# A change to a kernel

A Trainium2 kernel in raw Bass. Each change is traced through the code before it is run; then its result is given, and at the end why.

## The inputs

From the reference program:

~~~python
kernel_name = 'mk_conv_preact_d1_conv_nchw256_r2_33fb9d'
_drawn_inputs = setup_inputs
def setup_inputs(seed: int=0):
    np.random.seed(seed)
    _w = jnp.asarray
    def _rec_inputs():
        import jax
        import jax.numpy as jnp
        _gk = jax.random.key(seed)
        x = -0.0003929 + 0.9999 * jax.random.normal(jax.random.fold_in(_gk, 1), (32, 128, 32, 32), jnp.float32)
        return x
    x = _rec_inputs()
    def _L0_conv_setup():
        import jax, jax.numpy as jnp
        import numpy as np
        KERNEL = 3
        PAD = KERNEL // 2
        def cal_wfft_ortho(weight, n, cout, cin):
            nf = n // 2 + 1
            vfft = jnp.fft.rfft2(weight, s=(n, n), norm='ortho')
            vfft = jnp.transpose(vfft, (2, 3, 0, 1))
            vH = jnp.conj(jnp.swapaxes(vfft, -1, -2))
            wfft = vH @ vfft
            perturb_ratio = 1e-05
            eps = jnp.mean(jnp.diagonal(wfft, axis1=-2, axis2=-1), axis=-1) * perturb_ratio
            m = wfft.shape[-1]
            wfft = wfft + eps[..., None, None] * jnp.eye(m, dtype=wfft.dtype)
            N = vfft.shape[-2]
            I = jnp.eye(N, dtype=wfft.dtype)
            ortho = I - 2.0 * (vfft @ jnp.linalg.solve(wfft, vH))
            ortho = ortho[:, :, :cout, :cin]
            return ortho.reshape(n * nf, cout, cin)
        key = jax.random.key(seed)
        k1, k2, k3 = jax.random.split(key, 3)
        B, C, H = (32, 128, 32)
        x = jax.random.normal(k1, (B, C, H, H), dtype=jnp.float32)
        weight = jax.random.normal(k2, (C, C - 1, KERNEL, KERNEL), dtype=jnp.float32) * 0.05
        bias = jax.random.normal(k3, (C,), dtype=jnp.float32) * 0.01
        return {'x': x, 'weight': weight, 'bias': bias}
    _L0_conv_all = _L0_conv_setup()
    _L0_conv_in = {k: v for k, v in _L0_conv_all.items() if k in ('weight', 'bias')}
    del _L0_conv_all
    return {'x': x, 'L0_conv_weight': _L0_conv_in['weight'], 'L0_conv_bias': _L0_conv_in['bias']}
def setup_inputs(seed=0):
    import zlib
    import numpy as np
    out = dict(_drawn_inputs(seed))
    spreads = {}
    factors = {}
    for name, (base, spread) in spreads.items():
        noise = np.random.default_rng([zlib.crc32(name.encode()), seed]).standard_normal(out[name].shape)
        drawn = base * np.exp(spread * noise) if base else spread * noise
        out[name] = jnp.asarray(drawn.astype(out[name].dtype))
    for name, factor in factors.items():
        out[name] = (out[name] * factor).astype(out[name].dtype)
    return out
~~~

## The kernel

This version passes the check below. Parts that the changes do not touch are left out, as marked.

~~~python
import numpy as np
import concourse.bass as bass
from concourse import mybir
from contextlib import ExitStack
F32 = mybir.dt.float32
I32 = mybir.dt.int32
ALU = mybir.AluOpType
ACT = mybir.ActivationFunctionType
AX = mybir.AxisListType
P = 128
NB, C, CI, H = 32, 128, 127, 32
HW = H * H
N = H + 2
BATCHES, QUADS, G = 5, 29, 4
FB = QUADS * G
NF = BATCHES * 2 * FB
B = 16
NP = C // B
COLS = C + NB
HALF = NB // 2
ROWC = 2 * FB
SP_ = 32
GROUPS = [(s, min(3, QUADS - s)) for s in range(0, QUADS, 3)]
NG = len(GROUPS)
SHIFTS = [(a, b) for a in range(-2, 3) for b in range(-2, 3) if (a, b) != (0, 0)] + [(0, 0)]
ND = len(SHIFTS)
TRI = [sum(C - B * r for r in range(p)) for p in range(NP + 1)]
# ... lines 28 to 31 left out
HC = 3
FT_W = 8 * NK2 + 4 * N + 4 * H + HC * H
CONST_AT, CONST_W = {}, 0
for _name, _w in [("ident", P), ("turn", P), ("avg", P), ("trace", P), ("group", G), ("ngroup", G),
                  ("eblock", B), ("eye", B), ("unit", 2 * B), ("tri", B * B)]:
    CONST_AT[_name] = (CONST_W, _w)
    CONST_W += _w
def frequencies():
    f = [(k1, k2) for k2 in list(range(1, N // 2)) for k1 in range(N)]
    f += [(k1, k2) for k2 in (0, N // 2) for k1 in range(N // 2 + 1)]
    return np.array(f).reshape(BATCHES, G, QUADS, 2).transpose(0, 2, 1, 3)
def fourier_tables():
    t = 2 * np.pi / N
    k2s = np.array(K2S)
    hh, ww, k1 = np.arange(H), np.arange(H), np.arange(N)
# ... lines 47 to 51 left out
    ch, sh = np.cos(t * hh[:, None] * k1[None]), np.sin(t * hh[:, None] * k1[None])
    for j in range(4):
        f1[j, :, j, :, 0], f1[j, :, j, :, 1] = cw, -sw
    for j in range(2):
        f2[j, 0, :, j, 0], f2[j, 0, :, j, 1] = ch, -sh
        f2[j, 1, :, j, 0], f2[j, 1, :, j, 1] = sh, ch
    i1[0, 0, :, 0], i1[0, 1, :, 0] = ch.T, -sh.T
    i1[0, 0, :, 1], i1[0, 1, :, 1] = sh.T, ch.T
# ... lines 60 to 62 left out
    i1[1, 0, :, 0], i1[1, 1, :, 0] = half[:, None] * ch.T, -half[:, None] * sh.T
# ... lines 64 to 74 left out
def tables():
# ... lines 76 to 79 left out
    coef = np.zeros((BATCHES, 8, QUADS, 4, G, 2))
    for n in range(ND):
        coef[:, n % 8, :, n // 8, :, 0] = np.cos(pd[..., n])
        coef[:, n % 8, :, n // 8, :, 1] = -np.sin(pd[..., n])
    coef = np.repeat(coef[:, :, None], B, axis=2).reshape(BATCHES, P, QUADS * 4 * G * 2)
    epsc = np.cos(pd).transpose(2, 0, 1, 3)
    epsc = np.repeat(epsc, NB, axis=0).reshape(P, BATCHES * QUADS * ND)
# ... lines 87 to 89 left out
    c["ident"] = np.eye(P)
# ... lines 91 to 98 left out
    c["eblock"] = (i[:, None] % B == np.arange(B)[None]) & (ri[:, None] == 0)
    c["eye"] = i[:, None] % B == np.arange(B)[None]
    unit = np.zeros((P, 2 * B))
    unit[:, 0] = 1
    c["unit"] = unit
# ... lines 104 to 107 left out
def spread(ap, axis, n):
    a = ap.unsqueeze(axis)
    shape = list(a.shape)
    shape[axis] = n
    return a.to_broadcast(shape)
def build(nc, x, w, bias, fourier, coef, epsc, const, out):
    ctx = ExitStack()
    with ctx:
        arena = ctx.enter_context(nc.sbuf_tensor("arena", [P, 53100], F32))
        psum = [ctx.enter_context(nc.psum_tensor(f"bank{i}", [P, 512], F32)) for i in range(8)]
        shift_mats = nc.dram_tensor("shift_mats", (ND, C, C), F32).ap()
        xhat = nc.dram_tensor("xhat", (BATCHES, NP, P, 2 * QUADS * HALF), F32).ap()
        yhat = nc.dram_tensor("yhat", (2, NFREQ, NB * C), F32).ap()
        class Carve:
            def __init__(self, at):
                self.at = at
            def __call__(self, *shape):
                n = int(np.prod(shape))
# ... lines 126 to 135 left out
        K = {n: consts[:, a:a + wd] for n, (a, wd) in CONST_AT.items()}
        bias_t = keep(1)
        gn_scale, gn_shift = keep(NB), keep(NB)
        eps_all = keep(BATCHES * QUADS)
        terms = keep(4, TRI[NP])
        BASE = keep.at
        unit = K["unit"].rearrange("p (r i) -> p r i", r=2)
# ... lines 143 to 145 left out
        shift_sb = a(ND, C)
        diag = a(ND, C)
        diag_sum, e_d = a(ND), a(ND)
        eps_tab = a(BATCHES * QUADS, ND)
        eps_prod = a(BATCHES * QUADS, ND)
        with ExitStack() as es:
            sem = lambda n: es.enter_context(nc.semaphore(n))
            s_const, s_w, s_tab, s_wt, s_wt_copied, s_a, s_a_copied = map(
                sem, ["s_const", "s_w", "s_tab", "s_wt", "s_wt_copied", "s_a", "s_a_copied"])
            s_chain, s_diag, s_trace, s_shift, s_ad_out, s_terms, s_zero = map(
                sem, ["s_chain", "s_diag", "s_trace", "s_shift", "s_ad_out", "s_terms", "s_zero"])
            per = 4
            nbank = (ND + per - 1) // per
            with nc.Block() as block:
                @block.sync
                def _(sp):
                    sp.dma_start(w_sb, w).then_inc(s_w, 16)
                    sp.dma_start(consts, const).then_inc(s_const, 16)
                    sp.dma_start(bias_t, bias).then_inc(s_const, 16)
                    sp.dma_start(eps_tab, epsc.rearrange("p (a b) -> p a b", b=ND)).then_inc(s_tab, 16)
                    sp.wait_ge(s_shift, 1)
                    sp.dma_start(shift_mats.rearrange("d i j -> i d j"), shift_sb).then_inc(s_ad_out, 16)
                    sp.wait_ge(s_ad_out, 16)
# ... lines 169 to 180 stand in the diff
                @block.tensor
                def _(pe):
                    pe.wait_ge(s_w, 16)
                    pe.wait_ge(s_const, 32)
                    for t in range(9):
                        ins = pe.transpose(psum[t // 4][0:CI, (t % 4) * C:(t % 4) * C + C],
                                           w_sb.rearrange("o (c t) -> o c t", t=9)[:, :, t], K["ident"])
                    ins.then_inc(s_wt, 1)
                    pe.wait_ge(s_wt_copied, 1)
                    for n, (d1, d2) in enumerate(SHIFTS):
                        if n % per == 0 and n // per >= 2:
                            pe.wait_ge(s_a_copied, n // per - 1)
                        pairs = [(a1, a2) for a1 in range(3) for a2 in range(3)
                                 if 0 <= a1 - d1 < 3 and 0 <= a2 - d2 < 3]
                        for m, (a1, a2) in enumerate(pairs):
                            ins = pe.matmul(psum[4 + (n // per) % 2][:, (n % per) * C:(n % per) * C + C],
                                            w_t[0:CI, 3 * a1 + a2, :], w_t[0:CI, 3 * (a1 - d1) + a2 - d2, :],
                                            start=m == 0, stop=m == len(pairs) - 1)
                        if n % per == per - 1 or n == ND - 1:
                            ins.then_inc(s_a, 1)
                    pe.wait_ge(s_diag, 1)
                    pe.matmul(psum[3][:, 0:ND], K["trace"], diag_sum, start=True, stop=True).then_inc(s_trace, 1)
                @block.scalar
                def _(act):
                    act.wait_ge(s_wt, 1)
                    for bank in range(3):
                        n = min(4, 9 - 4 * bank)
                        ins = act.copy(w_t[0:CI, 4 * bank:4 * bank + n, :],
                                       psum[bank][0:CI, 0:n * C].rearrange("p (t c) -> p t c", c=C))
                    ins.then_inc(s_wt_copied, 1)
                    for g in range(nbank):
                        n = min(per, ND - per * g)
                        act.wait_ge(s_a, g + 1)
                        act.copy(shift_sb[:, per * g:per * g + n, :],
                                 psum[4 + g % 2][:, 0:n * C].rearrange("p (t c) -> p t c", c=C)).then_inc(s_a_copied, 1)
                @block.vector
                def _(dve):
                    n = [0]
                    def link(ins):
                        n[0] += 1
                        ins.then_inc(s_chain, 1)
                        dve.wait_ge(s_chain, n[0])
                    ident_d = spread(K["ident"], 1, ND)
                    dve.wait_ge(s_const, 32)
                    dve.wait_ge(s_a_copied, nbank)
                    link(dve.tensor_tensor(diag, shift_sb, ident_d, ALU.mult))
                    dve.tensor_reduce(diag_sum, diag, AX.X, ALU.add).then_inc(s_diag, 1)
                    dve.wait_ge(s_trace, 1)
                    link(dve.tensor_copy(e_d, psum[3][:, 0:ND]))
                    link(dve.tensor_tensor(diag, ident_d, spread(e_d, 2, C), ALU.mult))
                    dve.tensor_tensor(shift_sb, shift_sb, diag, ALU.add).then_inc(s_shift, 1)
                    dve.wait_ge(s_tab, 16)
                    link(dve.tensor_tensor(eps_prod, eps_tab, spread(e_d, 1, BATCHES * QUADS), ALU.mult))
                    dve.tensor_reduce(eps_all, eps_prod, AX.X, ALU.add)
# ... lines 235 to 246 left out
        TA, S1, TB, S2 = [psum[0:2], psum[2:4], psum[4:6], psum[6:8]]
        with ExitStack() as es:
# ... lines 249 to 254 left out
            with nc.Block() as block:
                @block.sync
                def _(sp):
                    for h in range(2):
                        for q in range(4):
                            if h:
                                sp.wait_ge(s_ta, 2 * (4 * q + 4))
                            sp.dma_start(x_half[:, 4 * q:4 * q + 4, :],
                                         x[h * HALF + 4 * q:h * HALF + 4 * q + 4].rearrange("b c n -> c b n")).then_inc(s_x[q], 16)
                        if h == 0:
                            sp.dma_start(tab, fourier).then_inc(s_tab, 16)
                    for h in range(2):
                        sp.wait_ge(s_s2_cp, 3 * (h + 1) * HALF)
                        for p in range(NP):
                            for bt in range(BATCHES):
                                for r in range(2):
                                    src = xs[p * B:p * B + B, r, bt * FB:(bt + 1) * FB, :].rearrange(
                                        "i (g s) b -> i g (s b)", g=G)
                                    dst = xhat[bt, p, :, h * QUADS * HALF:(h + 1) * QUADS * HALF].rearrange(
                                        "(g r i) n -> i g r n", i=B, r=2)[:, :, r, :]
                                    sp.dma_start(dst, src).then_inc(s_stored, 16)
                    sp.wait_ge(s_stored, 16 * NP * BATCHES * 2 * 2)
                @block.scalar
                def _(act):
                    def copy_a(c):
                        if c >= 2:
                            act.wait_ge(s_s1, 3 * (c - 1))
                        for j in range(2):
                            act.wait_ge(s_ta, 2 * c + j + 1)
                            act.copy(x_t[:, c % 2, 4 * j:4 * j + 4, :],
                                     TA[j][:, :].rearrange("p (k c) -> p k c", c=C)).then_inc(s_ta_cp, 1)
                    def copy_1(c):
                        if c >= 2:
                            act.wait_ge(s_tb, 3 * (c - 1))
                        for j in range(3):
# ... lines 290 to 292 left out
                            act.copy(along_w[:, c % 2, :, 12 * j:12 * j + 4 * n],
# ... lines 294 to 303 left out
                def _(pe):
                    def tr_a(c):
                        pe.wait_ge(s_norm, c + 1)
                        for j in range(2):
                            if c:
                                pe.wait_ge(s_ta_cp, 2 * (c - 1) + j + 1)
                            for k in range(4 * j, 4 * j + 4):
                                ins = pe.transpose(TA[j][:, (k % 4) * C:(k % 4) * C + C],
                                                   x_half[:, c % HALF, k * P:k * P + P], K["ident"])
# ... lines 313 to 323 left out
                    def tr_b(c):
                        pe.wait_ge(s_s1_cp, 3 * c + 3)
                        for j in range(3):
# ... lines 327 to 329 left out
                            for i in range(3):
                                kp = 3 * j + i
                                ins = pe.transpose(TB[u % 2][:, i * C:i * C + C],
                                                   along_w[:, c % 2, 4 * kp:4 * kp + 4, :].rearrange("p a b -> p (a b)"), K["ident"])
# ... lines 334 to 344 left out
                    for h in range(2):
# ... lines 346 to 348 left out
                        pe.matmul(psum[6][:, 0:HALF], K["avg"], mv[:, :, 0], start=True, stop=True).then_inc(s_mean, 1)
                        pe.wait_ge(s_sq, h + 1)
                        pe.matmul(psum[7][:, 0:HALF], K["avg"], sq, start=True, stop=True).then_inc(s_vg, 1)
# ... lines 352 to 365 left out
                def _(dve):
                    cnt = [0]
                    def link(ins):
                        cnt[0] += 1
                        ins.then_inc(s_chain, 1)
                        dve.wait_ge(s_chain, cnt[0])
                    def norm(c):
                        dve.tensor_scalar(x_half[:, c % HALF, :], x_half[:, c % HALF, :], gn_scale[:, c:c + 1],
                                          gn_shift[:, c:c + 1], ALU.mult, ALU.add).then_inc(s_norm, 1)
# ... lines 375 to 382 left out
                    def copy_2(c):
                        for j in range(3):
                            u = 3 * c + j
                            dve.wait_ge(s_s2, u + 1)
                            ps = S2[u % 2][:, 0:12 * N].rearrange("p (k r n) -> p r k n", r=2, n=N)
                            m = 6 if j < 2 else 4
                            ins = dve.tensor_copy(
                                xs[:, :, 6 * j * N:(6 * j + m) * N, c % HALF].rearrange("p r (k n) -> p r k n", n=N),
                                ps[:, :, 0:m, :])
                            if j == 2:
                                ins = dve.tensor_copy(
                                    xs[:, :, (NK2 - 2) * N:, c % HALF].rearrange("p r (k n) -> p r k n", k=2),
                                    ps[:, :, m:, 0:N // 2 + 1])
                            ins.then_inc(s_s2_cp, 1)
                    for h in range(2):
# ... lines 398 to 402 left out
                        link(ins)
# ... lines 404 to 408 left out
                        link(dve.tensor_tensor(sq, psum[6][:, 0:HALF], mv[:, :, 0], ALU.subtract))
                        link(dve.tensor_tensor(sq, sq, sq, ALU.mult))
                        dve.tensor_tensor(sq, sq, mv[:, :, 1], ALU.add).then_inc(s_sq, 1)
                        dve.wait_ge(s_vg, h + 1)
                        link(dve.tensor_scalar(var_g, psum[7][:, 0:HALF], 1e-5, None, ALU.add))
                        dve.reciprocal(r0, var_g).then_inc(s_r0, 1)
                        dve.wait_ge(s_r0, h + 1)
                        dve.wait_ge(s_y0, h + 1)
                        link(dve.reciprocal(ry, y0))
                        link(dve.tensor_tensor(ry, ry, r0, ALU.mult))
                        link(dve.tensor_tensor(ry, ry, y0, ALU.add))
                        link(dve.tensor_scalar(gn_scale[:, hs], ry, 0.5, None, ALU.mult))
                        dve.scalar_tensor_tensor(gn_shift[:, hs], psum[6][:, 0:HALF], -1.0, gn_scale[:, hs],
                                                 ALU.mult, ALU.mult).then_inc(s_gn, 1)
                        dve.wait_ge(s_gn, h + 1)
                        if h:
                            dve.wait_ge(s_stored, 16 * NP * BATCHES * 2)
# ... lines 426 to 436 left out
        U = a(QUADS, NP, COLS)
        Uf = U.rearrange("p s q c -> p s (q c)")
        rhs = a(2, QUADS, HALF)
        coef_t = a(QUADS, 32)
        phase = a(2, 4, P)
        bdp = [a(18 * P) for _ in range(2)]
        bdl = a(2, 3, P)
        cd = a(2, 3, P)
        ce = a(32, SP_)
        dt = a(B, SP_)
        R = a(B, 2, B)
        prod = a(2, B * 2 * B)
        E = prod.rearrange("p a (b c) -> p (a b) c", c=32)
        ys = bdl.rearrange("p a b c -> p (a b c)")[:, 0:4 * C].rearrange("p (a r c) -> p a r c", a=2, r=2)
        eps_b = a(QUADS)
# ... lines 452 to 459 stand in the diff
        def k_of(p, g):
            return p * NG + g
        def col_of(p, k):
            lo = B * (p - 1)
            return Uf[:, :, lo:lo + (COLS - B) * k].rearrange("p s (q c) -> p s q c", c=COLS - B)[:, :, :, 0:B]
        def rhs_cols():
            lo = C - B
            return Uf[:, :, lo:lo + (COLS - B) * NP].rearrange("p s (q c) -> p s q c", c=COLS - B)[:, :, :, 0:NB]
        sem_names = ["coef_in", "phase_made", "m_done", "m_copied", "rhs_in", "rhs_set", "zeroed", "ident_set",
                     "turned_l", "turned_p", "turned_r", "bdl_im", "bdl_re", "bdp_im", "bdp_re", "bdr_im", "bdr_re",
                     "part_done", "part_copied", "last_done", "added", "chain", "d0_read", "cd_made", "u_done",
                     "u_copied", "y_done", "y_copied", "eps_set", "y_out0", "y_out1"]
        with ExitStack() as es:
            S = {n: es.enter_context(nc.semaphore(n)) for n in sem_names}
            nums = [v.num for v in S.values()]
            assert max(nums) - min(nums) == len(nums) - 1
            with nc.Fori(0, BATCHES) as bt:
                with nc.Block() as block:
                    @block.sync
                    def _(sp):
                        sp.dma_start(coef_t, coef[bass.ds(bt, 1), :, :].rearrange(
                            "a p (s n) -> p (a s) n", n=32)).then_inc(S["coef_in"], 16)
                        for p in range(NP):
                            if p:
                                sp.wait_ge(S["rhs_set"], p)
                            sp.dma_start(rhs, xhat[bass.ds(bt, 1), p, :, :].rearrange(
                                "a p (h s b) -> p (a h) s b", h=2, s=QUADS)).then_inc(S["rhs_in"], 16)
                        for s in range(QUADS):
                            sp.wait_ge(S["y_copied"], s + 1)
                            for r in range(2):
                                rows = yhat[r].rearrange("(a g s) (b c) -> a g s b c", a=BATCHES, g=G, c=C)
                                sp.dma_start(rows[bass.ds(bt, 1), :, s].rearrange("a g b c -> (a g) b c"),
                                             ys[:, s % 2, r, :]).then_inc(S[f"y_out{s % 2}"], 16)
                        sp.wait_ge(S["y_out0"], 32 * ((QUADS + 1) // 2))
                        sp.wait_ge(S["y_out1"], 32 * (QUADS // 2))
                    @block.gpsimd
                    def _(pool):
                        def phases(m):
                            for s in range(QUADS):
                                k = m * QUADS + s
                                if k >= 2:
                                    pool.wait_ge(S["m_done"], k - 1)
                                pool.tensor_tensor(phase[:, k % 2, :, :].rearrange("p a (b c) -> p (a b) c", c=B),
                                                   spread(coef_t[:, s, :], 2, B), spread(K["eye"], 1, 32),
                                                   ALU.mult).then_inc(S["phase_made"], 1)
# ... lines 505 to 518 stand in the diff
                        set_rhs(1)
                        phases(1)
                        for p in range(1, NP):
                            for g, (s, n) in enumerate(GROUPS):
                                j = k_of(p - 1, g)
                                pool.wait_ge(S["u_copied"], j + 1)
                                if j >= 2:
                                    pool.wait_ge(S["last_done"], j - 1)
                                v = bdl[:, j % 2, 0:n, :].rearrange("p s (g r m) -> p s g r m", g=G, r=2)
                                pool.tensor_tensor(v[:, :, :, 0, :], spread(U[:, s:s + n, p - 1, 0:B], 2, G),
                                                   spread(spread(K["ngroup"], 1, n), 3, B), ALU.mult).then_inc(S["bdl_re"], 1)
                            pool.wait_ge(S["added"], p * NG)
                            set_ident(p)
                            if p == 1:
                                phases(2)
                            if p + 1 == NP:
                                continue
                            set_rhs(p + 1)
                            k = p
                            for g, (s, n) in enumerate(GROUPS):
# ... lines 539 to 542 left out
                                for t in range(n):
                                    ins = pool.tensor_tensor(
                                        v[:, t, :, :, 0, :], spread(col_of(p + 1, k)[:, s + t], 2, G),
                                        spread(spread(K["ngroup"], 1, k), 3, B), ALU.mult)
                                ins.then_inc(S["bdp_re"], 1)
                        for s in range(QUADS):
                            if s % 3 == 0:
                                pool.wait_ge(S["u_copied"], k_of(NP - 1, s // 3) + 1)
# ... lines 551 to 554 left out
                            v = bdp[s % 2][:, 0:NP * 2 * P].rearrange("p (q r g m) -> p q r g m", q=NP, r=2, g=G)
                            pool.tensor_tensor(v[:, :, 0, :, :], spread(rhs_cols()[:, s], 2, G),
                                               spread(spread(K["group"], 1, NP), 3, NB), ALU.mult).then_inc(S["bdr_re"], 1)
                    @block.tensor
                    def _(pe):
                        def form(m):
                            lo, hi = TRI[M_PASSES[m][0]], TRI[M_PASSES[m][1]]
                            for s in range(QUADS):
                                k = m * QUADS + s
# ... lines 564 to 566 left out
                                for ch in range(4):
                                    ins = pe.matmul(psum[6 + k % 2][:, 0:hi - lo], phase[:, k % 2, ch, :],
                                                    terms[:, ch, lo:hi], start=ch == 0, stop=ch == 3)
                                ins.then_inc(S["m_done"], 1)
                        def apply(p, g):
# ... lines 572 to 574 left out
                            if k >= 2:
                                pe.wait_ge(S["u_copied"], k - 1)
                            for t in range(n):
                                ins = pe.matmul(psum[k % 2][:, t * COLS:(t + 1) * COLS], cd[:, k % 2, t, :],
                                                U[:, s + t, p, :], start=True, stop=True)
                            ins.then_inc(S["u_done"], 1)
                        def turn_last(p, g):
                            s, n = GROUPS[g]
                            j = k_of(p - 1, g)
                            pe.wait_ge(S["u_copied"], j + 1)
                            if j >= 1:
                                pe.wait_ge(S["bdl_im"], j)
                            pe.matmul(psum[4][:, 0:n * B], K["turn"], U[:, s:s + n, p - 1, 0:B],
                                      start=True, stop=True).then_inc(S["turned_l"], 1)
                        def last(p, g):
# ... lines 590 to 595 left out
                            for t in range(n):
                                ins = pe.matmul(psum[2 + j % 2][:, t * COLS:(t + 1) * COLS], bdl[:, j % 2, t, :],
                                                U[:, s + t, p - 1, :], start=True, stop=True)
                            ins.then_inc(S["last_done"], 1)
                        def turn_part(p, g):
# ... lines 601 to 604 left out
                            pe.matmul(psum[5][:, 0:n * (p - 1) * B], K["turn"], col_of(p, p - 1)[:, s:s + n],
                                      start=True, stop=True).then_inc(S["turned_p"], 1)
                        def part(p, g):
                            s, n = GROUPS[g]
                            j = k_of(p - 2, g)
                            pe.wait_ge(S["bdp_im"], j + 1)
                            pe.wait_ge(S["bdp_re"], j + 1)
                            bank = psum[6 + (NM + j) % 2]
                            if j >= 2:
                                pe.wait_ge(S["part_copied"], j - 1)
                            else:
                                pe.wait_ge(S["m_copied"], NM - 1 + j)
                            w_ = COLS - B
                            for t in range(n):
                                for q in range(p - 2, -1, -1):
                                    skip = B * (p - q - 1)
# ... lines 621 to 630 stand in the diff
                        for p in range(NP):
                            if p == 0:
                                pe.wait_ge(S["rhs_set"], 1)
                            if p == 1:
                                pe.wait_ge(S["zeroed"], 1)
                            pe.wait_ge(S["ident_set"], p + 1)
                            for i in range(NG + 3):
                                if i < NG:
                                    apply(p, i)
                                if p + 1 < NP and 0 <= i - 2 < NG:
                                    turn_last(p + 1, i - 2)
                                if p + 1 < NP and 0 <= i - 3 < NG:
                                    last(p + 1, i - 3)
                            if p + 1 == NP:
                                break
                            if p == 0:
                                form(2)
                            if p + 2 < NP:
# ... lines 649 to 656 left out
                        def turn_rhs(s):
                            pe.wait_ge(S["u_copied"], k_of(NP - 1, s // 3) + 1)
                            if s >= 2:
                                pe.wait_ge(S["bdr_im"], s - 1)
                            else:
                                pe.wait_ge(S["bdl_im"], (NP - 1) * NG)
                                pe.wait_ge(S["bdp_im"], NJP)
                            pe.matmul(psum[4 + s % 2][:, 0:NP * NB], K["turn"], rhs_cols()[:, s],
                                      start=True, stop=True).then_inc(S["turned_r"], 1)
                        pe.wait_ge(S["part_copied"], NJP)
                        turn_rhs(0)
                        for s in range(QUADS):
                            if s + 1 < QUADS:
                                turn_rhs(s + 1)
                            pe.wait_ge(S["bdr_im"], s + 1)
                            pe.wait_ge(S["bdr_re"], s + 1)
                            if s >= 2:
                                pe.wait_ge(S["y_copied"], s - 1)
                            v = bdp[s % 2][:, 0:NP * 2 * P].rearrange("p (q r m) -> p q r m", q=NP, r=2)
# ... lines 676 to 682 stand in the diff
                        def rows(m):
                            r0, r1 = M_PASSES[m]
                            for s in range(QUADS):
                                k = m * QUADS + s
# ... lines 687 to 696 stand in the diff
                        for p in range(NP):
# ... lines 698 to 705 stand in the diff
                                continue
                            def im_part(g):
                                s, n = GROUPS[g]
                                j = k_of(p, g)
                                act.wait_ge(S["turned_p"], j + 1)
                                if j >= 2:
                                    act.wait_ge(S["part_done"], j - 1)
                                k = p + 1
                                v = bdp[j % 2][:, 0:n * k * P].rearrange("p (s g r m) -> p s g r m", s=n * k, g=G, r=2)
                                for g_ in range(G):
                                    ins = act.activation(v[:, :, g_, 1, :], psum[5][:, 0:n * k * B].rearrange(
                                        "p (s m) -> p s m", m=B), ACT.Copy, scale=K["group"][:, g_:g_ + 1])
                                ins.then_inc(S["bdp_im"], 1)
                            im_part(0)
                            for g, (s, n) in enumerate(GROUPS):
                                if g + 1 < NG:
                                    im_part(g + 1)
                                j = k_of(p, g)
# ... lines 724 to 731 stand in the diff
                            if s >= 2:
                                act.wait_ge(S[f"y_out{s % 2}"], 32 * (s // 2))
                            act.activation(ys[:, s % 2, :, :].rearrange("p a b -> p (a b)"), psum[6 + s % 2][:, 0:2 * C],
                                           ACT.Copy, scale=eps_b[:, s:s + 1]).then_inc(S["y_copied"], 1)
                    @block.vector
                    def _(dve):
                        cnt = [0]
                        def link(ins):
# ... lines 740 to 762 stand in the diff
                            for _ in range(3):
                                link(dve.reciprocal(inv_root, root))
                                link(dve.tensor_tensor(inv_root, inv_root, half_rd, ALU.mult))
                                link(dve.scalar_tensor_tensor(root, root, 0.5, inv_root, ALU.mult, ALU.add))
                            link(dve.tensor_tensor(scale_tri, K["tri"].rearrange("p (k m) -> p k m", k=B), spread(root, 1, B), ALU.mult))
                            Ev = E.rearrange("p (r m) (t i) -> p r i m t", r=2, t=2)
                            for ro, ti, h, sign in ((0, 0, 0, 1.0), (1, 0, 1, 1.0), (0, 1, 1, -1.0), (1, 1, 0, 1.0)):
                                ins = dve.scalar_tensor_tensor(Ev[:, ro, :, :, ti], R[:, :, h, :], sign, scale_tri, ALU.mult, ALU.mult)
                            link(ins)
                            link(dve.transpose(ce.rearrange("p a b -> p (a b)"), E.rearrange("p a b -> p (a b)")))
                        def c_diag(p, g):
                            s, n = GROUPS[g]
                            k = k_of(p, g)
                            if k >= 2:
                                dve.wait_ge(S["u_done"], k - 1)
                            dve.tensor_tensor(
                                cd[:, k % 2, 0:n, :].rearrange("p s (g m) -> p s g m", g=G),
                                spread(ce[:, :, s:s + n].rearrange("p m s -> p s m"), 2, G),
                                spread(spread(K["group"], 1, n), 3, 32), ALU.mult).then_inc(S["cd_made"], 1)
                        def im_last(p, g):
                            s, n = GROUPS[g]
                            j = k_of(p - 1, g)
                            dve.wait_ge(S["turned_l"], j + 1)
                            if j >= 2:
                                dve.wait_ge(S["last_done"], j - 1)
                            v = bdl[:, j % 2, 0:n, :].rearrange("p s (g r m) -> p s g r m", g=G, r=2)
                            dve.tensor_tensor(v[:, :, :, 1, :],
                                              spread(psum[4][:, 0:n * B].rearrange("p (s m) -> p s m", m=B), 2, G),
                                              spread(spread(K["group"], 1, n), 3, B), ALU.mult).then_inc(S["bdl_im"], 1)
                        def add(p, g):
                            s, n = GROUPS[g]
                            j = k_of(p - 1, g)
# ... lines 795 to 807 stand in the diff
                            if p == 0:
                                dve.wait_ge(S["rhs_set"], 2)
                                dve.wait_ge(S["zeroed"], 1)
                                dve.wait_ge(S["m_copied"], 2 * QUADS)
                            elif p + 1 < NP:
                                dve.wait_ge(S["part_copied"], p * NG)
                            for i in range(NG + 4):
                                if i < NG:
                                    c_diag(p, i)
                                if p + 1 < NP and 0 <= i - 2 < NG:
                                    im_last(p + 1, i - 2)
                                if p + 1 < NP and 0 <= i - 4 < NG:
                                    add(p + 1, i - 4)
                            if p + 1 < NP:
                                dve.wait_ge(S["added"], (p + 1) * NG)
                                factor()
                        for s in range(QUADS):
# ... lines 825 to 829 left out
                            v = bdp[s % 2][:, 0:NP * 2 * P].rearrange("p (q r g m) -> p q r g m", q=NP, r=2, g=G)
                            dve.tensor_tensor(v[:, :, 1, :, :],
                                              spread(psum[4 + s % 2][:, 0:NP * NB].rearrange("p (q m) -> p q m", m=NB), 2, G),
                                              spread(spread(K["group"], 1, NP), 3, NB), ALU.mult).then_inc(S["bdr_im"], 1)
# ... lines 834 to 846 left out
        S1, TB, S2 = psum[0:2], psum[2:4], psum[4:8]
        CW = HC * NK2 * 2
        UNITS = [(0, 4), (4, 8), (8, NHC)]
        with ExitStack() as es:
# ... lines 851 to 858 left out
            with nc.Block() as block:
                @block.sync
                def _(sp):
                    sp.wait_ge(s_zero, 1)
                    for q in range(NB // BQ):
                        if q >= 2:
                            sp.wait_ge(s_s1, 3 * (q - 1) * BQ)
                        cols = slice(q * BQ * C, (q + 1) * BQ * C)
                        for r in range(2):
                            sp.dma_start(y_t[r * N:(r + 1) * N, q % 2, 0:NK2 - 2, :],
                                         yhat[r, 0:inner, cols].rearrange("(k n) c -> n k c", n=N)).then_inc(s_yl[q % 2], 16)
                            sp.dma_start(y_t[r * N:r * N + N // 2 + 1, q % 2, NK2 - 2:, :],
                                         yhat[r, inner:, cols].rearrange("(k n) c -> n k c", k=2)).then_inc(s_yl[q % 2], 16)
                        if q == 0:
                            sp.dma_start(tab, fourier).then_inc(s_tab, 16)
                        for b in range(BQ * q, BQ * q + BQ):
                            if b >= 4:
                                sp.wait_ge(s_lin, b - 3)
                            sp.dma_start(x_in[:, b % 4, :], x[b]).then_inc(s_xin[b % 4], 16)
                @block.scalar
                def _(act):
                    def copy_1(b):
                        if b >= 2:
                            act.wait_ge(s_tb, 3 * (b - 1))
                        for j in range(3):
                            u = 3 * b + j
                            act.wait_ge(s_s1, u + 1)
                            act.copy(along_h[:, b % 2, :, 12 * j:12 * j + 12],
# ... lines 887 to 896 left out
                def _(pe):
                    pe.wait_ge(s_tab, 16)
                    for it in range(NB + 2):
# ... lines 900 to 915 left out
                        if 0 <= b < NB:
                            pe.wait_ge(s_s1_cp, 3 * b + 3)
                            flat = along_h[:, b % 2, :, :].rearrange("p a b -> p (a b)")
                            for j, (c0, c1) in enumerate(UNITS):
# ... lines 920 to 922 left out
                                for k in range(c0, c1):
                                    n = min(CW, 2 * NK2 * H - k * CW)
                                    ins = pe.transpose(TB[u % 2][0:n, (k - c0) * C:(k - c0 + 1) * C],
                                                       flat[:, k * CW:k * CW + n], K["ident"])
# ... lines 927 to 941 left out
                def _(dve):
                    dve.memset(y_t[0:2 * N, :, NK2 - 2:, :], 0.0).then_inc(s_zero, 1)
                    dve.tensor_scalar(gs1, gn_scale, -1.0, 1.0, ALU.mult, ALU.add)
                    dve.tensor_scalar(gs2, gn_shift, -1.0, bias_t, ALU.mult, ALU.add).then_inc(s_aff, 1)
                    for it in range(1, NB + 2):
# ... lines 947 to 961 left out
                        if b >= 0:
                            dve.wait_ge(s_lin, b + 1)
                            for j, (c0, c1) in enumerate(UNITS):
                                u = 3 * b + j
                                dve.wait_ge(s_s2, u + 1)
                                lo, hi = c0 * HC * H, min(HW, c1 * HC * H)
                                ins = dve.tensor_tensor(res[:, b % 4, lo:hi], S2[u % 4][:, 0:hi - lo],
                                                        res[:, b % 4, lo:hi], ALU.add)
# ... lines 970 to 995 left out
~~~

## The check

Each version is built for the chip and then run in the instruction-level simulator with its race detector on. The run must end, and the outputs must be finite and agree with the reference within bounds. A version can fail by a data race, a semaphore race, a deadlock, NaN or inf, wrong values, a read of memory that it has not written, or a refusal by the build. The simulator fills memory that was never written with NaN and refuses most reads of bytes that still belong to an earlier tile. The race detector takes semaphore waits and drains, with what follows from them, as order. Queue order serves between TensorE's matmuls and transposes, except in the row-tile case below; on another engine it does not order a compute instruction's write after an earlier compute instruction's read, whatever the distance. It also counts as data races, when nothing orders them, two engines on one PSUM bank and 32-partition quadrant, reads included; two matmuls from different row tiles of one tiling mode into one bank and quadrant; and two Pool instructions in which different Q7 cores both read or both write the same 16 partitions, the cores being counted from each operand's start partition. A wait on an engine's compute instruction covers its earlier compute instructions. Most reads of SBUF or PSUM bytes last written under another tensor's name are refused, padding included.

## Change 1, to the kernel above

~~~diff
--- before.py
+++ after.py
@@ -169,12 +169,11 @@
                     sp.wait_ge(s_zero, 1)
                     for p in range(NP):
                         for ch in range(3):
-                            for slot in range(8):
-                                sp.dma_start(terms[slot * B:slot * B + B, ch, TRI[p]:TRI[p + 1]],
-                                             shift_mats[ch * 8 + slot, B * p:B * p + B, B * p:]).then_inc(s_terms, 16)
+                            sp.dma_start(terms[:, ch, TRI[p]:TRI[p + 1]],
+                                         shift_mats[ch * 8:ch * 8 + 8, B * p:B * p + B, B * p:]).then_inc(s_terms, 16)
                         sp.dma_start(terms[0:B, 3, TRI[p]:TRI[p + 1]],
                                      shift_mats[24, B * p:B * p + B, B * p:]).then_inc(s_terms, 16)
-                    sp.wait_ge(s_terms, 16 * NP * ND)
+                    sp.wait_ge(s_terms, 16 * NP * 4)
                 @block.gpsimd
                 def _(pool):
                     pool.memset(terms[:, 3, :], 0.0).then_inc(s_zero, 1)
@@ -452,8 +451,9 @@
         rd, root, inv_root, half_rd = a(B), a(B), a(B), a(B)
         q3 = a(3, B)
         scale_tri = a(B, B)
+        col = a(2, B)
         print("floats used", a.at)
-        D_AT = COLS - B
+        IW = COLS - B
         M_PASSES = [(0, 1), (1, 4), (4, 8)]
         NM = QUADS * len(M_PASSES)
         NJP = (NP - 2) * NG
@@ -505,14 +505,14 @@
                         def set_rhs(p):
                             pool.wait_ge(S["rhs_in"], 16 * (p + 1))
                             for hh in range(2):
-                                lo = C - B * (p + 1) + hh * HALF
+                                lo = C - B * p + hh * HALF
                                 ins = pool.tensor_copy(U[:, :, p, lo:lo + HALF], rhs[:, hh, :, :])
                             ins.then_inc(S["rhs_set"], 1)
                         def set_ident(p):
-                            pool.tensor_copy(U[:, :, p, D_AT:], spread(K["eblock"], 1, QUADS)).then_inc(S["ident_set"], 1)
+                            pool.tensor_copy(U[:, :, p, 0:B], spread(K["eblock"], 1, QUADS)).then_inc(S["ident_set"], 1)
                         pool.wait_ge(S["coef_in"], 16)
                         phases(0)
-                        pool.memset(U[:, :, 1:, C:D_AT], 0.0).then_inc(S["zeroed"], 1)
+                        pool.memset(U[:, :, 1:, IW:], 0.0).then_inc(S["zeroed"], 1)
                         pool.wait_ge(S["d0_read"], 1)
                         set_ident(0)
                         set_rhs(0)
@@ -621,10 +621,8 @@
                                     pe.matmul(bank[:, t * w_:t * w_ + COLS - skip],
                                               bdp[j % 2][:, (t * (p - 1) + q) * P:(t * (p - 1) + q + 1) * P],
                                               U[:, s + t, q, skip:], start=q == p - 2, stop=False)
-                                pe.matmul(bank[:, t * w_:t * w_ + B], K["ident"], U[:, s + t, p, D_AT:],
-                                          start=False, stop=False)
-                                ins = pe.matmul(bank[:, t * w_ + B:t * w_ + COLS - B * p], K["ident"],
-                                                U[:, s + t, p, 0:D_AT - B * p], start=False, stop=True)
+                                ins = pe.matmul(bank[:, t * w_:t * w_ + COLS - B * p], K["ident"],
+                                                U[:, s + t, p, 0:COLS - B * p], start=False, stop=True)
                             ins.then_inc(S["part_done"], 1)
                         form(0)
                         form(1)
@@ -676,7 +674,7 @@
                             for r in range(2):
                                 for q in range(NP - 1, -1, -1):
                                     ins = pe.matmul(psum[6 + s % 2][:, r * C:r * C + B * (q + 1)], v[:, q, r, :],
-                                                    U[:, s, q, D_AT - B * q:], start=q == NP - 1, stop=q == 0)
+                                                    U[:, s, q, IW - B * q:], start=q == NP - 1, stop=q == 0)
                             ins.then_inc(S["y_done"], 1)
                     @block.scalar
                     def _(act):
@@ -687,10 +685,7 @@
                                 act.wait_ge(S["m_done"], k + 1)
                                 for p in range(r0, r1):
                                     lo = TRI[p] - TRI[r0]
-                                    ins = act.copy(U[:, s, p, D_AT:], psum[6 + k % 2][:, lo:lo + B])
-                                    if p < NP - 1:
-                                        ins = act.copy(U[:, s, p, 0:C - B * (p + 1)],
-                                                       psum[6 + k % 2][:, lo + B:lo + C - B * p])
+                                    ins = act.copy(U[:, s, p, 0:C - B * p], psum[6 + k % 2][:, lo:lo + C - B * p])
                                 ins.then_inc(S["m_copied"], 1)
                         rows(0)
                         rows(1)
@@ -698,8 +693,9 @@
                             for g, (s, n) in enumerate(GROUPS):
                                 k = k_of(p, g)
                                 act.wait_ge(S["u_done"], k + 1)
-                                act.copy(U[:, s:s + n, p, :], psum[k % 2][:, 0:n * COLS].rearrange(
-                                    "p (s c) -> p s c", c=COLS)).then_inc(S["u_copied"], 1)
+                                ps = psum[k % 2][:, 0:n * COLS].rearrange("p (s c) -> p s c", c=COLS)
+                                act.copy(U[:, s:s + n, p, 0:IW], ps[:, :, B:])
+                                act.copy(U[:, s:s + n, p, IW:], ps[:, :, 0:B]).then_inc(S["u_copied"], 1)
                             if p == 0:
                                 rows(2)
                             if p + 2 >= NP:
@@ -724,8 +720,7 @@
                                 act.wait_ge(S["part_done"], j + 1)
                                 w_ = COLS - B
                                 ps = psum[6 + (NM + j) % 2][:, 0:n * w_].rearrange("p (s c) -> p s c", c=w_)
-                                act.copy(U[:, s:s + n, p + 2, D_AT:], ps[:, :, 0:B])
-                                act.copy(U[:, s:s + n, p + 2, 0:C], ps[:, :, B:w_]).then_inc(S["part_copied"], 1)
+                                act.copy(U[:, s:s + n, p + 2, 0:w_], ps).then_inc(S["part_copied"], 1)
                         act.wait_ge(S["eps_set"], 1)
                         for s in range(QUADS):
                             act.wait_ge(S["y_done"], s + 1)
@@ -740,23 +735,39 @@
                             cnt[0] += 1
                             ins.then_inc(S["chain"], 1)
                             dve.wait_ge(S["chain"], cnt[0])
+                        def mark(ins):
+                            cnt[0] += 1
+                            ins.then_inc(S["chain"], 1)
+                            return cnt[0]
+                        def await_(count):
+                            dve.wait_ge(S["chain"], count)
                         def factor():
                             link(dve.transpose(R.rearrange("p a b c -> p (a b c)"), dt.rearrange("p a b -> p (a b)")))
+                            link(dve.tensor_copy(col, R[:, 0, :, :]))
                             for j in range(B):
                                 n = B - 1 - j
-                                link(dve.reciprocal(rd[:, j:j + 1], R[:, j, 0, j:j + 1]))
-                                if n:
-                                    dve.tensor_scalar(q3[:, 1:3, 0:n], R[:, j, :, j + 1:], rd[:, j:j + 1], -1.0, ALU.mult, ALU.mult)
-                                    link(dve.tensor_scalar(q3[:, 0, 0:n], R[:, j, 1, j + 1:], rd[:, j:j + 1], None, ALU.mult))
-                                link(dve.tensor_copy(R[:, j, :, j:], unit[:, :, 0:B - j]))
-                                if n:
-                                    pr = [prod[:, h, 0:B * 2 * n].rearrange("p (k r i) -> p k r i", k=B, r=2) for h in range(2)]
-                                    for h in range(2):
-                                        ins = dve.tensor_tensor(pr[h], spread(spread(R[:, :, h, j], 2, 2), 3, n),
-                                                                spread(q3[:, 1 - h:3 - h, 0:n], 1, B), ALU.mult)
-                                    link(ins)
-                                    link(dve.tensor_tensor(R[:, :, :, j + 1:], R[:, :, :, j + 1:], pr[0], ALU.add))
-                                    link(dve.tensor_tensor(R[:, :, :, j + 1:], R[:, :, :, j + 1:], pr[1], ALU.add))
+                                c_rd = mark(dve.reciprocal(rd[:, j:j + 1], col[:, 0, j:j + 1]))
+                                if n == 0:
+                                    c_unit = mark(dve.tensor_copy(R[:, j, :, j:], unit[:, :, 0:B - j]))
+                                    await_(c_unit)
+                                    continue
+                                await_(c_rd)
+                                dve.tensor_scalar(q3[:, 1:3, 0:n], col[:, :, j + 1:], rd[:, j:j + 1], -1.0, ALU.mult, ALU.mult)
+                                dve.tensor_scalar(q3[:, 0, 0:n], col[:, 1, j + 1:], rd[:, j:j + 1], None, ALU.mult)
+                                c_unit = mark(dve.tensor_copy(R[:, j, :, j:], unit[:, :, 0:B - j]))
+                                await_(c_unit)
+                                pr = [prod[:, h, 0:B * 2 * n].rearrange("p (k r i) -> p k r i", k=B, r=2) for h in range(2)]
+                                c_pr = [mark(dve.tensor_tensor(pr[h], spread(spread(R[:, :, h, j], 2, 2), 3, n),
+                                                               spread(q3[:, 1 - h:3 - h, 0:n], 1, B), ALU.mult))
+                                        for h in range(2)]
+                                await_(c_pr[0])
+                                c_col = mark(dve.tensor_tensor(col[:, :, j + 1:], R[:, j + 1, :, j + 1:], pr[0][:, j + 1], ALU.add))
+                                await_(c_col)
+                                c_add = mark(dve.tensor_tensor(R[:, :, :, j + 1:], R[:, :, :, j + 1:], pr[0], ALU.add))
+                                c_col = mark(dve.tensor_tensor(col[:, :, j + 1:], col[:, :, j + 1:], pr[1][:, j + 1], ALU.add))
+                                await_(c_add)
+                                c_add = mark(dve.tensor_tensor(R[:, :, :, j + 1:], R[:, :, :, j + 1:], pr[1], ALU.add))
+                                await_(c_col)
                             dve.tensor_scalar(half_rd, rd, 0.5, None, ALU.mult)
                             link(dve.tensor_scalar(root.bitcast(I32), rd.bitcast(I32), 1, None, ALU.arith_shift_right))
                             link(dve.tensor_scalar(root.bitcast(I32), root.bitcast(I32), float(0x1FBD1DF5), None, ALU.add))
@@ -795,13 +806,13 @@
                             dve.wait_ge(S["last_done"], j + 1)
                             ps = psum[2 + j % 2][:, 0:n * COLS].rearrange("p (s c) -> p s c", c=COLS)
                             dve.tensor_tensor(dt[:, :, s:s + n], ps[:, :, 0:B].rearrange("p s c -> p c s"),
-                                              U[:, s:s + n, p, D_AT:].rearrange("p s c -> p c s"), ALU.add)
-                            dve.tensor_tensor(U[:, s:s + n, p, 0:D_AT], ps[:, :, B:], U[:, s:s + n, p, 0:D_AT],
+                                              U[:, s:s + n, p, 0:B].rearrange("p s c -> p c s"), ALU.add)
+                            dve.tensor_tensor(U[:, s:s + n, p, B:], ps[:, :, B:], U[:, s:s + n, p, B:],
                                               ALU.add).then_inc(S["added"], 1)
                         dve.tensor_copy(eps_b, eps_all[:, bass.ds(bt * QUADS, QUADS)]).then_inc(S["eps_set"], 1)
                         dve.tensor_copy(dt[:, :, QUADS:], spread(K["eblock"], 2, SP_ - QUADS))
                         dve.wait_ge(S["m_copied"], QUADS)
-                        dve.tensor_copy(dt[:, :, 0:QUADS], U[:, :, 0, D_AT:].rearrange("p s c -> p c s")).then_inc(S["d0_read"], 1)
+                        dve.tensor_copy(dt[:, :, 0:QUADS], U[:, :, 0, 0:B].rearrange("p s c -> p c s")).then_inc(S["d0_read"], 1)
                         dve.wait_ge(S["d0_read"], 1)
                         factor()
                         for p in range(NP):
~~~

### Trace

1. The hunks, in order.
- terms load: eight 16-partition DMAs become one 128-partition DMA for each `p` and `ch`; the final count on `s_terms` changes.
- `col = a(2, B)` is new; `D_AT` becomes `IW` = 160-16 = 144.
- `set_rhs`, `set_ident` and the memset use new columns of `U`.
- `part`: two identity matmuls merge into one.
- y matmul: `D_AT` is renamed `IW`.
- `rows`: two copies become one.
- `u_copied`: one ACT copy becomes two.
- `part_copied`: two copies become one.
- `factor`: pivot row kept in `col`, `link` replaced by `mark`/`await_`.
- `add` and the `d0_read` copy: new columns of `U`.

2. Terms load. For p=0, `shift_mats[0:8, 0:16, 0:]` has 8*16*128 elements and `terms[:, 0, 0:128]` has 128*128, so the counts agree. Partition slot*16+i receives matrix ch*8+slot, row i, as before. For p=7 the width is 16 on both sides. DMAs number 8*(3+1)=32, each adding 16, and the wait is 16*8*4=512, which matches. Is the 3-D DRAM side against a 2-D SBUF side accepted?

3. Space. `col` adds 32 floats, 128 bytes per partition, in an arena of 53100 floats (212400 bytes). Growth is small; the total cannot be formed from the printed lines.

4. Layout of `U` before a row block is applied. `rows` writes `0:C-16p` with the diagonal block at 0:16, and `set_rhs(p)` writes 32 columns from 128-16p. For p=0 these are 0:128 and 128:160. For p=1 they are 0:112 and 112:144, with the memset giving 144:160. For p=7 they are 0:16 and 16:48. Are any columns read unwritten? `apply(p)` reads all 160. For p>=2 `part_copied` writes 0:144 and the memset holds 144:160. The bank supplying that copy is filled to 144 by the first matmul, q=p-2, with skip 16 and width 144. The merged identity matmul reads 0:160-16p, all written by `rows` and `set_rhs`. This closes.

5. Identity and diagonal. `set_ident(0)` overwrites `U[:, :, 0, 0:16]` after `d0_read`, whose copy reads the same 0:16. `set_ident(p)` follows `added` at p*NG, and `add` increments on its second instruction, after the `dt` instruction that reads `U[..., 0:B]`; the wait covers both. In `add`, the `dt` read is at 0:16 and the in-place write at 16:160, so they do not overlap. `dt` gains ps[0:16] plus the diagonal, as before.

6. After `apply`, PSUM columns 0:16 hold the former identity part and 16:160 the remainder. ACT writes the remainder to 0:144 and the first part to `IW:`. That is the order the old code produced directly, so `col_of`, `rhs_cols`, `skip` and `turn_last` keep their meaning. `u_copied` rides on the second copy, and a wait on it covers the first. The y matmul reads from 144-16q, with the same number as before.

7. `factor`, first trip, j=0, n=15. The linked copy sets `col` to row 0 of `R`, both halves, [P,2,16]. The reciprocal reads `col[:, 0, 0:1]`, and `await_(c_rd)` follows. Both `q3` writes and `c_unit` come next; `await_(c_unit)` covers them all. Two products are written; `await_(c_pr[0])` precedes the first update of `col`, which reads row 1 of `R` and, of the products, only `pr[0][:, 1]`, shape [P,2,15]. `await_(c_col)` also covers `pr[1]`, issued earlier. `c_add` then changes `R` after the read of row 1 has finished.

8. Tail of the same trip. The second `c_col` reads and writes `col`, ordered by the previous await. `await_(c_add)` waits for the first add. The second `c_add` then reads and writes `R[:, :, :, 1:]`. The last wait is `await_(c_col)`, and this `c_col` was issued before the second `c_add`. If the second `c_add` has count N, the wait is for N-1. The second `c_add` is therefore still open at the end of the trip.

9. Values. `col[:, :, 1:]` equals old row 1 plus both products, the same sum as `R[:, 1, :, 1:]`, and the next trip reads exactly these columns. The arithmetic order is kept.

10. Middle trip, j=7. Does `c_unit`, writing `R[:, 7, :, 7:]`, meet the open `c_add` of trip 6 on `R[:, :, :, 7:]`? Before `c_unit` stands `await_(c_rd)`; the reciprocal is a later instruction on the same engine, and a wait on it covers the earlier `c_add`. The products' reads of `R[:, :, h, 7]` are covered too. Trips 1 to 14 close this way.

11. Last trip, j=15, n=0. The printed order is `c_rd = mark(dve.reciprocal(...))`, then `if n == 0:`, `c_unit = mark(dve.tensor_copy(R[:, j, :, j:], unit[:, :, 0:B - j]))`, then `await_(c_unit)`. No `await_(c_rd)` stands between them. The last wait before this copy is trip 14's `await_(c_col)`, at N-1. The open instruction is trip 14's second add, which reads and writes `R[:, :, :, 15:]`, all 16 rows. The copy writes `R[:, 15, :, 15:16]`, two elements per partition inside that range.

12. Does anything else order the pair? Both are on VectorE, and the reciprocal between them touches only `col` and `rd`. The check's race detector does not take VectorE queue order as ordering a write after an earlier read. The Trainium skill (VectorE) describes a pipeline flush between ops but says it is a start-to-start gap and not a visibility fence. The old code linked the second add before going on; the diff removed that wait, and only trips with n>0 regain it through `c_rd`. The suspicion stands: the add's read, and its write, of `R[:, 15, :, 15]` are unordered with the copy's write.

13. The rest of `factor`. `await_(c_unit)` covers every earlier instruction, so `half_rd` reading `rd` and the later reads of `R` are ordered. The semaphore `chain` has one incrementing engine, counting upward, so no wait is met by a foreign increment.

14. Weighing. Layout, counts and arithmetic are consistent; the other doubts are the rank mismatch of the terms DMA and the arena total. The unguarded copy in the last pivot trip occurs on every call of `factor`, first before p=0 in the first batch iteration, and does not depend on schedule. The forecast is a reported data race on `R`.

Verdict before the run: it fails with a data race (chance of passing: 10 in 100).

### Result

The version failed with a data race.

~~~text
RaceCondition: Single-core race (core 0)
WRITE(arena) without proper synchronization with prior op WRITE(arena) which is DVE instruction #534, but this WRITE is only synchronized with DVE instructions through #533.
Prior Instruction I-8827 : DVE TensorTensor wait:S[chain]>=120 out=[dt.float32@arena_set+51049:[[53100, 128], [16, 32]]] in=[dt.float32@arena_set+51049:[[53100, 128], [16, 32]], dt.float32@arena_set+52058:[[53100, 128], [1, 32]]] op=AluOpType.add  update:S[chain]++1
Current Instruction I-8830 : DVE TensorCopy out=[dt.float32@arena_set+51529:[[53100, 128], [16, 2]]] in=[dt.float32@arena_set+552:[[53100, 128], [16, 2]]]  update:S[chain]++1
~~~

## Trying a fix

Steps 11 and 12 found this. The prior write, #534, waiting on `chain` at 120, is trip 14's second add, count 122; `await_(c_col)` orders only through #533, count 121. The current copy starts at 51529 = 51049 + 15*32, row 15. It needs `await_(c_rd)`, count 123, first.

~~~diff
--- before.py
+++ after.py
@@ -749,4 +749,5 @@
                                 c_rd = mark(dve.reciprocal(rd[:, j:j + 1], col[:, 0, j:j + 1]))
                                 if n == 0:
+                                    await_(c_rd)
                                     c_unit = mark(dve.tensor_copy(R[:, j, :, j:], unit[:, :, 0:B - j]))
                                     await_(c_unit)
~~~

The reciprocal is issued after the open add, so waiting for it covers that add's reads and writes of `R` before the last copy, as trips 1 to 14 already do. No increment is added, so the `chain` counts stay as they were. The remaining risk is a later fault that the early stop hid, in the new columns of `U` or the split `u_copied`; the columns recounted in the trace agree, so it weighs little. Chance of passing: 90 in 100.

The patched version passed the check.

The pass confirms that ordering the last pivot copy behind the open add removes the reported race, and that the check finds no later fault; the patched version was not run on a chip. The patch cures the fault. It also makes that copy wait for the last reciprocal, though the add itself, named by `await_(c_add)` at the same place, is all that the copy has to wait for.

## Why change 1 failed

The check counts waits and drains as order between VectorE instructions, not queue order; that rule of the check decides the case. Before the change the second add stood in `link`, so every trip with `n>0` ended with it complete.

Chip harm is unclear: the Trainium skill's VectorE page measures stale same-engine read-after-write, which one intervening VectorE op removed, and a reciprocal stands between here.

The trace in hindsight. The forecast was right. Steps 8, 11 and 12 decided it, and they hold. Step 12 named the add's read and its write; the message reports the write-write pair. The failing run already settled step 3 on space and whether the builder accepts the ranks in step 2, since the build completed and the run reached `factor`. No deciding step rested on a left-out line.

To carry over. When a chain of waits after every instruction is thinned to selected counts, list the instructions that no wait covers at each loop end. Trace each path of the next trip, the special last one separately, for a read of elements that they write, or a write to elements that they read or write, before a wait that covers them.
